# A change to a kernel

A Trainium2 kernel in raw Bass. Each change is traced through the code before it is run; then its result is given, and at the end why.

## The inputs

From the reference program:

~~~python
kernel_name = 'mk_conv_preact_d4_conv_nchw32_ce6e27'
~~~

The reference program's inputs, by name, type and shape:

~~~text
x: float32 [16, 32, 256, 256]
L0_conv_coeff_real: float32 [32, 32, 32, 32]
L0_conv_coeff_imag: float32 [32, 32, 32, 32]
L0_conv_proj: float32 [32, 32]
L1_conv_weights: float32 [4, 256, 256]
L1_conv_conv_w: float32 [32, 128]
L1_conv_conv_b: float32 [32]
L2_conv_w1: float32 [32, 128]
L2_conv_b1: float32 [128]
L2_conv_w2: float32 [128, 288]
L2_conv_b2: float32 [288]
L3_conv_mlp_w: float32 [1, 1]
L3_conv_mlp_b: float32 [1]
L3_conv_conv_w: float32 [32, 64, 1, 1]
L3_conv_conv_b: float32 [32]
L3_conv_convout_w: float32 [32, 2, 7, 7]
L3_conv_convout_b: float32 [32]
~~~

## The kernel

This version passes the check below. Parts that the changes do not touch are left out, as marked.

~~~python
from contextlib import ExitStack
import numpy as np
import concourse.bass as bass
from concourse import mybir
F32 = mybir.dt.float32
ALU = mybir.AluOpType
ACT = mybir.ActivationFunctionType
AX = mybir.AxisListType
P = 128
C = 32
H = W = 256
Q = P // C
# ... lines 13 to 22 left out
    def __init__(self, eng, sem, base=0):
        self.eng, self.sem, self.base, self.n = eng, sem, base, 0
# ... lines 25 to 28 left out
def phase_sem(nc, mem, name):
    handle = nc.alloc_semaphore(name=name)
    mem.sems.append(handle)
    return handle
def wait_alone(eng, sem, value, passed):
    eng.wait_ge(sem, value)
    eng.sem_inc(passed, 1)
# ... lines 36 to 44 left out
def loads(eng, sem, pairs):
    for dst, src in pairs:
        eng.dma_start(dst, src).then_inc(sem, 16)
# ... lines 48 to 57 left out
def setup_phase(nc, top, io, gates, x2_guard, t):
    with Phase(nc) as mem:
        sb = lambda n, s: mem.enter_context(nc.sbuf_tensor(n, s, F32))
# ... lines 61 to 66 left out
        with nc.Block() as block:
            @block.sync
            def _(sp):
                sp.dma_start(raw[:, :, :, :], io["scan_w"].rearrange("d (p l) k -> p d l k", p=P)).then_inc(s["raw"], 16)
                n = 6
                for dst, src, m in ((wd, "conv1_T", 4), (wm, "conv3_T", 2)):
                    for i in range(m):
                        sp.dma_start(dst[:, i, :], bass.AP(io[src].tensor, i * C * C, [[C, C], [0, Q], [1, C]])).then_inc(s["small"], 16)
                for name, src in (("bias1", "conv1_b"), ("bias3", "conv3_b"), ("bias_att", "att_b")):
                    sp.dma_start(t[name][:, :], bass.AP(io[src].tensor, 0, [[1, C], [0, Q], [1, 1]])).then_inc(s["small"], 16)
# ... lines 77 to 91 left out
            def _(dve):
# ... lines 93 to 95 left out
                for k, (dst, src, m) in enumerate(((t["w_dir"], wd, 4), (t["w_mix"], wm, 2))):
                    for i in range(m):
                        dve.tensor_tensor(dst[:, i, :].rearrange("p (o q) -> p o q", q=Q),
                                          src[:, i, :].unsqueeze(2).to_broadcast([P, C, Q]),
                                          t["quarter"][:, :].unsqueeze(1).to_broadcast([P, C, Q]), ALU.mult).then_inc(s["wide"], 1)
# ... lines 101 to 104 left out
            def _(act):
                act.wait_ge(s["raw"], 16)
                act.wait_ge(s["zeroed"], 2)
                for i in range(4):
                    fwd = i % 2 == 0
                    dst = sig[:, i, :, 1:H] if fwd else sig[:, i, :, 0:H - 1]
                    src = raw[:, i, :, 0:H - 1] if fwd else raw[:, i, :, 1:H]
                    last = act.activation(dst, src, ACT.Sigmoid)
                last.then_inc(s["sig"], 1)
def stats_from_rows(nc, top, tag, NB, bn, mask, norm):
    E = NB * C * 2
    with Phase(nc) as mem:
        sb = lambda n, s: mem.enter_context(nc.sbuf_tensor(tag + n, s, F32))
# ... lines 118 to 121 left out
        ps = mem.enter_context(nc.psum_tensor(tag + "ps", [P, E], F32))
# ... lines 123 to 125 left out
        with nc.Block() as block:
            @block.vector
            def _(dve):
# ... lines 129 to 132 left out
                ch.then(dve.tensor_reduce(mg[:, :], ps[:, :].rearrange("p (g e) -> p g e", e=4), AX.X, ALU.add))
                ch.then(dve.tensor_tensor(dev[:, :].rearrange("p (g e) -> p g e", e=4),
                                          mean_i.rearrange("p (g e) -> p g e", e=4),
                                          mg[:, :].unsqueeze(2).to_broadcast([P, NB * G, 4]), ALU.subtract))
# ... lines 137 to 140 left out
                ch.then(dve.tensor_reduce(vg[:, :], ps[:, :].rearrange("p (g e) -> p g e", e=4), AX.X, ALU.add))
                rstd_of(nc, dve, ch, s["root"], s["rooted"], vg[:, :], rg[:, :], tg[:, :])
                for k, v in enumerate((rg, mg)):
                    ch.then(dve.tensor_tensor(spread[:, k, :, :], v[:, :].rearrange("p (b g) -> p b g", g=G),
                                              mask.unsqueeze(1).to_broadcast([P, NB, G]), ALU.mult))
# ... lines 146 to 149 left out
            def _(pe):
                for k in range(2):
                    pe.wait_ge(s["feed"], k + 1)
                    src = mean_i if k == 0 else dev[:, :]
                    for n in range(0, E, 512):
                        m = min(512, E - n)
                        last = nc.tensor.matmul(ps[:, n:n + m], ones[:, :], src[:, n:n + m], start=True, stop=True)
# ... lines 157 to 161 left out
def stats_from_quarters(nc, top, tag, NB, mv, avg_in, avg_out, norm):
    with Phase(nc) as mem:
        sb = lambda n, s: mem.enter_context(nc.sbuf_tensor(tag + n, s, F32))
        dev = sb("dev", [P, NB])
        var, rs, tmp = sb("var", [P, NB]), sb("rs", [P, NB]), sb("tmp", [P, NB])
        ps = mem.enter_context(nc.psum_tensor(tag + "ps", [P, 3, 512], F32))
        s = {n: phase_sem(nc, mem, (tag + n)) for n in ("dve", "mm", "feed", "root", "rooted")}
        with nc.Block() as block:
            @block.vector
            def _(dve):
                ch = Chain(dve, s["dve"])
                dve.wait_ge(s["mm"], 1)
                ch.then(dve.tensor_copy(norm[:, :, 2], ps[:, 0, 0:NB]))
                ch.then(dve.tensor_tensor(dev[:, :], mv[:, :, 0], ps[:, 2, 0:NB], ALU.subtract))
# ... lines 176 to 179 left out
                ch.then(dve.tensor_copy(var[:, :], ps[:, 1, 0:NB]))
# ... lines 181 to 184 left out
            def _(pe):
                nc.tensor.matmul(ps[:, 2, 0:NB], avg_in[:, :], mv[:, :, 0], start=True, stop=True)
                nc.tensor.matmul(ps[:, 0, 0:NB], avg_out[:, :], mv[:, :, 0], start=True, stop=True).then_inc(s["mm"], 1)
                pe.wait_ge(s["feed"], 1)
                nc.tensor.matmul(ps[:, 1, 0:NB], avg_out[:, :], dev[:, :], start=True, stop=True).then_inc(s["mm"], 1)
# ... lines 190 to 195 left out
def spectrum_phase(nc, top, NB, x, io, bn, X):
    with Phase(nc) as mem:
        sb = lambda n, s: mem.enter_context(nc.sbuf_tensor("sp_" + n, s, F32))
# ... lines 199 to 207 left out
        sem = lambda n: phase_sem(nc, mem, ("sp_" + n))
# ... lines 209 to 212 left out
        def pipeline(eng, tile, turn, modes):
            def image(b, first):
                for k in range(NCG):
                    tile(b, k)
                    if k == 1 and not first:
                        modes(b - 1)
                    if k >= 1:
                        turn(b, k - 1)
                    elif not first:
                        turn(b - 1, NCG - 1)
            image(0, True)
            with eng.Fori(1, NB) as b:
                image(b, False)
            turn(NB - 1, NCG - 1)
            modes(NB - 1)
        with nc.Block() as block:
            @block.sync
            def _(sp):
                loads(sp, small, [(fh[:, :, :], io["dft_h"].rearrange("(t p) k -> p t k", p=P)),
                                  (fw[:, :, :, :], io["dft_w"].rearrange("(t p) a k -> p t a k", p=P)), (ident[:, :], io["ident"])])
                with sp.Fori(0, NB) as b:
# ... lines 234 to 241 left out
            def _(pe):
# ... lines 243 to 246 left out
                def tile(b, k):
                    pe.wait_ge(x_full[k], 32 * b + 32)
                    pe.wait_ge(b_copied, b * NCG + k + 1)
                    for m in range(2):
                        for h in range(2):
                            for t in range(2):
                                last = nc.tensor.matmul(psA[64 * t:64 * t + 64, k % 2, m, :].rearrange("p (e w) -> p e w", e=2), fh[:, h, :],
                                                        xin[:, k, h, 4 * m + t:4 * m + t + 3:2, :],
                                                        start=(h == 0), stop=(h == 1), tile_position=(0, 64 * t))
# ... lines 256 to 300 left out
            def _(dve):
                dve.sem_inc(x_free_dve, 4)
                with dve.Fori(0, NB) as b:
# ... lines 304 to 308 left out
def mixing_phase(nc, top, NB, io, X, norm, Y, maps):
# ... lines 310 to 312 left out
    with Phase(nc) as mem:
        sb = lambda n, s: mem.enter_context(nc.sbuf_tensor("mx_" + n, s, F32))
# ... lines 315 to 324 left out
        sem = lambda n: phase_sem(nc, mem, ("mx_" + n))
# ... lines 326 to 329 left out
        with nc.Block() as block:
            @block.sync
            def _(sp):
# ... lines 333 to 338 left out
                with sp.Fori(0, NG // 2) as pair:
# ... lines 340 to 346 left out
            def _(pool):
                pool.memset(zero[:, :], 0.0).then_inc(border, 1)
                pool.wait_ge(border, 1)
                with pool.Fori(0, NB) as b:
# ... lines 351 to 353 left out
            def _(dve):
# ... lines 355 to 360 left out
                with dve.Fori(0, NG // 2) as pair:
                    for u in range(2):
# ... lines 363 to 368 left out
                        dve.tensor_tensor(Xg[:, :, :], X[:, :, bass.ds(g * 64, 64)],
                                          norm[:, :, 0].unsqueeze(2).to_broadcast([P, NB, 64]), ALU.mult).then_inc(spread, 1)
# ... lines 371 to 376 left out
            def _(pe):
# ... lines 378 to 387 left out
                def modes(pair, u):
# ... lines 389 to 391 left out
                    for e in range(4):
                        pe.wait_ge(y_copied, g * 4 + e + 1)
                        for i in range(8):
                            k2 = 8 * e + i
                            W = W3[:, u, k2 // NQ, k2 % NQ, :, :].rearrange("p a o -> p (a o)")
# ... lines 397 to 401 left out
                with pe.Fori(0, NG // 2 - 1) as pair:
# ... lines 403 to 410 left out
            def _(act):
# ... lines 412 to 415 left out
                with act.Fori(0, NG // 2) as pair:
# ... lines 417 to 429 left out
def inverse_phase(nc, top, NB, x, io, Y, x1, bn):
    with Phase(nc) as mem:
        sb = lambda n, s: mem.enter_context(nc.sbuf_tensor("iv_" + n, s, F32))
# ... lines 433 to 439 left out
        sem = lambda n: phase_sem(nc, mem, ("iv_" + n))
        passed = sem("passed")
# ... lines 442 to 446 left out
        with nc.Block() as block:
            @block.sync
            def _(sp):
                loads(sp, small, [(eh[:, :], io["idft_h"]), (fw[:, :, :], io["idft_w"].rearrange("p (a w) -> p a w", a=2))])
                def load_modes(b, u):
                    for a in range(2):
                        for v in range(2):
                            row = (a ^ v) * 32
                            sp.dma_start(Yb[row:row + 32, u, :, v, :], Y[b, a].rearrange("o k l -> k o l")).then_inc(y_full[u], 16)
# ... lines 456 to 465 left out
                if NB > 2:
                    with sp.Fori(1, NB // 2) as pair:
# ... lines 468 to 472 left out
            def _(pool):
                with pool.Fori(0, NB // 2) as pair:
                    for u in range(2):
                        for k in range(NCG):
                            slot = u * NCG + k
                            wait_alone(pool, x_done, (pair * 2 + u) * NCG + k + 1, passed)
# ... lines 479 to 483 left out
            def _(pe):
# ... lines 485 to 495 left out
                def image(b, u, final):
                    pe.wait_ge(z_copied, b * 8 + 10)
                    for op in range(C // 2):
                        pe.wait_ge(added, b * 16 + op + 1)
                        for h in range(2):
                            last = nc.tensor.matmul(psI[:, (2 * op) % 4 + h, :, :].rearrange("p o w -> p (o w)"), Z[:, u, op, h * P:(h + 1) * P],
                                                    fw[:, :, :].rearrange("p o w -> p (o w)"), start=True, stop=True)
                        last.then_inc(i_ready, 1)
                        if op % 2 == 1 and not final:
                            rows(b + 1, 1 - u, op // 2)
                for n in range(8):
                    rows(0, 0, n)
                if NB > 2:
                    with pe.Fori(0, NB // 2 - 1) as pair:
                        for u in range(2):
                            image(pair * 2 + u, u, False)
                for u in range(2):
                    image(NB - 2 + u, u, u == 1)
            @block.scalar
            def _(act):
                act.sem_inc(z_copied, 2)
                with act.Fori(0, NB // 2) as pair:
# ... lines 518 to 524 left out
            def _(dve):
# ... lines 526 to 529 left out
                def image(pair, u):
                    b = pair * 2 + u
                    for k in range(NCG):
                        slot = u * NCG + k
                        dve.wait_ge(x_full[slot], pair * 32 + 32)
                        for i in range(CG // 2):
                            op = k * (CG // 2) + i
                            dve.wait_ge(i_ready, b * 16 + op + 18)
                            bank = (2 * op) % 4
                            xs = xin[:, slot, 2 * i:2 * i + 2, :, :]
                            dve.tensor_tensor(xs, xs, psI[:, bank:bank + 2, :, :].rearrange("p h c w -> p c h w"), ALU.add).then_inc(added, 1)
                        dve.wait_ge(added, b * 16 + (k + 1) * (CG // 2) + 2)
                        for c in range(CG):
                            last = dve.bn_stats(bn[:, b, k * CG + c, :], xin[:, slot, c, :, :])
                        last.then_inc(x_done, 1)
                negate(0, 0)
                if NB > 2:
                    with dve.Fori(0, NB // 2 - 1) as pair:
                        negate(pair, 1)
                        image(pair, 0)
                        negate(pair + 1, 0)
                        image(pair, 1)
                negate(NB // 2 - 1, 1)
                for u in range(2):
                    image(NB // 2 - 1, u)
# ... lines 555 to 568 left out
        last = dve.tensor_tensor_scan(flat(M[:, d, :], r), flat(gate[d], r), flat(S[:, d, :], r), 0.0, ALU.mult, ALU.min)
# ... lines 570 to 574 left out
def mix_directions(nc, ps, S, M, w_pos, w_neg, first, extra=None):
    for k in range(LE // 512):
        e = slice(k * 512, (k + 1) * 512)
        out = ps[:, k, :]
# ... lines 579 to 588 left out
def vertical_phase(nc, top, NB, x1, gates, t, norm, pb):
    with Phase(nc) as mem:
        sb = lambda n, s: mem.enter_context(nc.sbuf_tensor("ve_" + n, s, F32))
        img = sb("img", [P, 2, H, QR])
        xn, gt = sb("xn", [P, 2, LE]), sb("gate", [P, 4, 2, LE])
        S, M = sb("S", [P, 2, 2, LE]), sb("M", [P, 2, 2, LE])
        coef = sb("coef", [P, 2, 3])
        ps = mem.enter_context(nc.psum_tensor("ve_ps", [P, 4, 2, 512], F32))
        sem = lambda n: phase_sem(nc, mem, ("ve_" + n))
        img_full, img_out = [sem(f"img_full{i}") for i in range(2)], [sem(f"img_out{i}") for i in range(2)]
        gate_full = [sem(f"gate_full{i}") for i in range(4)]
        coef_ready, xn_ready, step, mixed, evac = sem("coef_ready"), sem("xn_ready"), sem("step"), sem("mixed"), sem("evac")
# ... lines 601 to 606 left out
        with nc.Block() as block:
            @block.sync
            def _(sp):
# ... lines 610 to 614 left out
                def image(b, u, first, last):
                    for k in range(NCH):
                        sp.wait_ge(step, (b * NCH + k) * 8 + 16)
                        load_gates((k + 3) % 4, (k + 3) % NCH)
                        if not first and k in STORE_AT:
                            sp.wait_ge(evac, b * NCH + 4)
                            move(sp, b - 1, STORE_AT.index(k), 1 - u, True, img_out[1 - u])
                        if not last and k in LOAD_AT:
                            if not first:
                                sp.wait_ge(img_out[1 - u], (b + u) * 32)
                            move(sp, b + 1, LOAD_AT.index(k), 1 - u, False, img_full[1 - u])
# ... lines 626 to 629 left out
                image(0, 0, True, False)
                image(1, 1, False, False)
                if NB > 4:
                    with sp.Fori(1, NB // 2 - 1) as pair:
                        for u in range(2):
                            image(pair * 2 + u, u, False, False)
                image(NB - 2, 0, False, False)
                image(NB - 1, 1, False, True)
                sp.wait_ge(evac, NB * NCH + 4)
# ... lines 639 to 645 left out
            def _(act):
                act.sem_inc(evac, 4)
                def unload(b, u, j):
                    act.wait_ge(mixed, b * NCH + j + 3)
                    act.activation(img[:, u, :, j * LN:(j + 1) * LN].rearrange("p h l -> p l h"),
                                   ps[:, j % 4, :, :].rearrange("p k (l r) -> p (k l) r", r=H), ACT.Copy).then_inc(evac, 1)
                def image(b, u, first):
                    if not first:
                        act.wait_ge(mixed, b * NCH)
                    act.activation(coef[:, u, :], norm[:, b, :], ACT.Copy).then_inc(coef_ready, 1)
                    act.wait_ge(coef_ready, b + 1)
                    act.wait_ge(img_full[u], b * 32 + (64 - 32 * u))
                    for k in range(NCH):
                        act.wait_ge(step, (b * NCH + k) * 8 + 8)
                        act.activation(xn[:, k % 2, :].rearrange("p (l r) -> p l r", r=H),
                                       img[:, u, :, k * LN:(k + 1) * LN].rearrange("p h l -> p l h"),
                                       ACT.Identity, scale=coef[:, u, 0:1], bias=coef[:, u, 1:2]).then_inc(xn_ready, 1)
                        if k >= 2:
                            unload(b, u, k - 2)
                        elif not first:
                            unload(b - 1, 1 - u, NCH - 2 + k)
                image(0, 0, True)
                image(1, 1, False)
                with act.Fori(1, NB // 2) as pair:
                    for u in range(2):
                        image(pair * 2 + u, u, False)
# ... lines 672 to 674 left out
            def _(dve):
                dve.sem_inc(step, 16)
                with dve.Fori(0, NB // 2) as pair:
# ... lines 678 to 685 left out
            def _(pe):
                pe.sem_inc(mixed, 2)
                with pe.Fori(0, NB) as b:
                    for k in range(NCH):
                        n = b * NCH + k
                        pe.wait_ge(step, n * 8 + 24)
                        pe.wait_ge(evac, n + 1)
                        mix_directions(nc, ps[:, k % 4, :, :], S[:, k % 2, :, :], M[:, k % 2, :, :],
                                       t["w_dir"], t["w_neg"], 2).then_inc(mixed, 1)
def horizontal_phase(nc, top, NB, x1, pb, gates, t, norm, x2, mv):
    with Phase(nc) as mem:
        sb = lambda n, s: mem.enter_context(nc.sbuf_tensor("ho_" + n, s, F32))
# ... lines 698 to 700 left out
        S, M = sb("S", [P, 2, 2, LE]), sb("M", [P, 2, 2, LE])
# ... lines 702 to 704 left out
        ps = mem.enter_context(nc.psum_tensor("ho_ps", [P, 4, 2, 512], F32))
        sem = lambda n: phase_sem(nc, mem, ("ho_" + n))
        passed = sem("passed")
# ... lines 708 to 711 left out
        xn_ready, step, mixed, evac, added, stat, agg_done = (sem("xn_ready"), sem("step"), sem("mixed"), sem("evac"), sem("added"), sem("stat"), sem("agg"))
        part = lambda a, b, k: a[b].rearrange("c (q r) w -> (c q) (r w)", q=Q)[:, k * LE:(k + 1) * LE]
        with nc.Block() as block:
            @block.sync
            def _(sp):
# ... lines 717 to 721 left out
                def image(b, first):
                    for k in range(NCH):
                        if first and k % (NCH // GP) == 0:
                            load_gates(k // (NCH // GP))
                        sp.wait_ge(stat, b * NCH + k + 1)
                        sp.dma_start(x_in[:, k % 4, :], part(x1, b, k)).then_inc(x_full[k % 4], 16)
                        sp.wait_ge(mixed, b * NCH + k + 1)
                        sp.dma_start(pb_in[:, k % 2, :, :], pb[b].rearrange("c s q r l -> (c s) q (r l)")[:, :, k * LN * QR:(k + 1) * LN * QR]).then_inc(pb_full[k % 2], 16)
                image(0, True)
                with sp.Fori(1, NB) as b:
                    image(b, False)
            @block.scalar
            def _(act):
                act.sem_inc(evac, 4)
# ... lines 736 to 741 left out
                def rectify(b, k):
# ... lines 743 to 746 left out
                    act.activation(y[:, k % 2, :], ps[:, k % 4, :, :].rearrange("p k n -> p (k n)"), ACT.Relu,
                                   bias=t["bias1"][:, 0:1]).then_inc(evac, 1)
                def image(b, first):
                    act.wait_ge(xn_ready, b * NCH + 1)
                    act.activation(coef[:, :], norm[:, b, :], ACT.Copy).then_inc(coef_ready, 1)
                    act.wait_ge(coef_ready, b + 1)
                    for k in range(NCH):
                        n = b * NCH + k
                        act.wait_ge(x_full[k % 4], b * (4 * NCH) + 16 * (k // 4 + 1))
                        act.wait_ge(step, n * 8 + 8)
                        act.activation(xn[:, k % 2, :], x_in[:, k % 4, :], ACT.Identity,
                                       scale=coef[:, 0:1], bias=coef[:, 1:2]).then_inc(xn_ready, 1)
                        if k >= 3:
                            store(b, k - 3)
                        elif not first:
                            store(b - 1, NCH - 3 + k)
                        if k >= 2:
                            rectify(b, k - 2)
                        elif not first:
                            rectify(b - 1, NCH - 2 + k)
                image(0, True)
                with act.Fori(1, NB) as b:
                    image(b, False)
# ... lines 770 to 776 left out
            def _(dve):
# ... lines 778 to 780 left out
                def add(b, k):
                    m = b * NCH + k
                    dve.wait_ge(evac, m + 5)
# ... lines 784 to 790 left out
                def aggregate(b):
                    wait_alone(dve, stat, b * NCH + NCH + 4, passed)
# ... lines 793 to 795 left out
                def image(b, first):
                    for k in range(NCH):
                        n = b * NCH + k
                        if first and k % (NCH // GP) == 0:
                            dve.wait_ge(gate_full[k // (NCH // GP)], 32)
                        dve.wait_ge(xn_ready, n + 2)
                        dve.wait_ge(mixed, n + 1)
                        scan_chunk(dve, n, xn[:, k % 2, :], [gt[:, d, k * LE:(k + 1) * LE] for d in range(2)],
                                   S[:, k % 2, :, :], M[:, k % 2, :, :], step)
                        if k >= 2:
                            add(b, k - 2)
                        elif not first:
                            add(b - 1, NCH - 2 + k)
                            if k == 1:
                                aggregate(b - 1)
                image(0, True)
                with dve.Fori(1, NB) as b:
                    image(b, False)
                for k in (NCH - 2, NCH - 1):
                    add(NB - 1, k)
                aggregate(NB - 1)
            @block.tensor
            def _(pe):
                pe.sem_inc(mixed, 2)
                with pe.Fori(0, NB) as b:
                    for k in range(NCH):
                        n = b * NCH + k
                        pe.wait_ge(step, n * 8 + 24)
                        pe.wait_ge(pb_full[k % 2], b * (8 * NCH) + 16 * (k // 2 + 1))
                        pe.wait_ge(evac, n + 1)
                        mix_directions(nc, ps[:, k % 4, :, :], S[:, k % 2, :, :], M[:, k % 2, :, :],
                                       t["w_dir"], t["w_neg"], 0, (t["ident"][:, :], pb_in[:, k % 2, :, :].rearrange("p q (r l) -> p r q l", l=QR))).then_inc(mixed, 1)
RT = 4
RE = RT * W
TAPS = 9
def kernels_phase(nc, top, NB, mv, norm, io, kern, shift, mean, avg):
    with Phase(nc) as mem:
        sb = lambda n, s: mem.enter_context(nc.sbuf_tensor("kn_" + n, s, F32))
        w1, b1 = sb("w1", [P, P]), sb("b1", [P, 1])
        w2, b2, ones = sb("w2", [P, C * TAPS]), sb("b2", [1, C * TAPS]), sb("ones", [1, NB])
        w2q, b2q = sb("w2q", [P, TAPS, Q, C]), sb("b2q", [1, TAPS, Q, C])
        turn = sb("turn", [P, P])
        pooled, hid = sb("pooled", [P, NB]), sb("hid", [P, NB])
        rs, total = sb("rs", [P, NB]), sb("total", [P, NB])
        ps = mem.enter_context(nc.psum_tensor("kn_ps", [P, 4, 512], F32))
        s = {n: phase_sem(nc, mem, ("kn_" + n)) for n in ("small", "dve", "pooled", "mm", "hid", "wide")}
        with nc.Block() as block:
            @block.sync
            def _(sp):
                loads(sp, s["small"], [
                    (w1[:, :], bass.AP(io["mlp_w1"].tensor, 0, [[P, C], [0, Q], [1, P]])),
                    (b1[:, :], io["mlp_b1"]), (w2[:, :], io["mlp_w2"]), (b2[:, :], io["mlp_b2"]),
                    (turn[:, :], io["cq_to_qc"]), (avg[0][:, :], io["avg_jc"]), (avg[1][:, :], io["avg_jc_cq"])])
            @block.vector
            def _(dve):
                ch = Chain(dve, s["dve"])
                dve.wait_ge(s["small"], 112)
                dve.memset(ones[:, :], 1.0).then_inc(s["wide"], 1)
                for q in range(Q):
                    for src, dst in ((w2, w2q), (b2, b2q)):
                        dve.tensor_copy(dst[:, :, q, :], src[:, :].rearrange("p (c t) -> p t c", t=TAPS)).then_inc(s["wide"], 1)
                ch.then(dve.tensor_tensor(pooled[:, :], mv[:, :, 0], norm[:, :, 2], ALU.subtract))
                ch.then(dve.scalar_tensor_tensor(pooled[:, :], pooled[:, :], 1.0 / Q, norm[:, :, 0], ALU.mult, ALU.mult))
                dve.sem_inc(s["pooled"], 1)
                dve.wait_ge(s["mm"], 2)
                ch.then(dve.tensor_copy(mean[:, :], ps[:, 1, 0:NB]))
                ch.then(dve.tensor_copy(rs[:, :], ps[:, 2, 0:NB]))
                dve.wait_ge(s["mm"], 3)
                ch.then(dve.tensor_tensor(kern[:, :, :], ps[:, 3, 0:TAPS * NB].rearrange("p (t b) -> p b t", t=TAPS),
                                          rs[:, :].unsqueeze(2).to_broadcast([P, NB, TAPS]), ALU.mult))
                ch.then(dve.tensor_reduce(total[:, :], kern[:, :, :], AX.X, ALU.add))
                ch.then(dve.scalar_tensor_tensor(shift[:, :], total[:, :], -1.0, mean[:, :], ALU.mult, ALU.mult))
                ch.then(dve.tensor_scalar(kern[:, :, 4], kern[:, :, 4], 1.0, None, ALU.add))
            @block.tensor
            def _(pe):
                pe.wait_ge(s["small"], 112)
                pe.wait_ge(s["pooled"], 1)
                nc.tensor.matmul(ps[:, 0, 0:NB], w1[:, :], pooled[:, :], start=True, stop=True).then_inc(s["mm"], 1)
                nc.tensor.matmul(ps[:, 1, 0:NB], turn[:, :], norm[:, :, 2], start=True, stop=True)
                nc.tensor.matmul(ps[:, 2, 0:NB], turn[:, :], norm[:, :, 0], start=True, stop=True).then_inc(s["mm"], 1)
                pe.wait_ge(s["hid"], 1)
                pe.wait_ge(s["wide"], 9)
                for n in range(TAPS):
                    out = ps[:, 3, n * NB:(n + 1) * NB]
                    nc.tensor.matmul(out, w2q[:, n, :, :].rearrange("p q c -> p (q c)"), hid[:, :], start=True, stop=False)
                    last = nc.tensor.matmul(out, b2q[:, n, :, :].rearrange("p q c -> p (q c)"), ones[:, :], start=False, stop=True)
                last.then_inc(s["mm"], 1)
            @block.scalar
# ... lines 884 to 902 stand in the diff
        sem = lambda n: phase_sem(nc, mem, ("dw_" + n))
# ... lines 904 to 941 stand in the diff
                        dve.wait_ge(agg_done, 2 * b + 1)
                    for q in range(Q):
                        last = dve.bn_stats(bns[:, s * Q + q, :], out[:, s % 4, q, :])
                    last.then_inc(stat, 1)
                def aggregate(b):
                    wait_alone(dve, stat, b * NS + NS + 4, passed)
# ... lines 948 to 994 stand in the diff
                for done in o_out:
                    act.sem_inc(done, 64)
                with act.Fori(0, NB // 2) as pair:
                    for u in range(2):
                        b = pair * 2 + u
                        act.wait_ge(evac, b * NS + 2)
# ... lines 1001 to 1007 stand in the diff
                                           ACT.Identity, bias=bias[:, u, :]).then_inc(evac, 1)
                            act.wait_ge(evac, b * NS + s + 3)
                            for j in range(4):
                                dst = bass.AP(x3.tensor, b * (C * HW) + (8 * s + 2 * j) * W, [[HW, C], [QR * W, Q], [1, 512]])
                                act.dma_start(dst, out[C * j:C * j + C, s % 4, :, :]).then_inc(o_out[s % 4], 16)
                for done in o_out:
                    act.wait_ge(done, NB * (16 * NS) + 64)
def gate_phase(nc, top, NB, x3, io, t, norm, fs, maps):
    NT = QR // RT
    with Phase(nc) as mem:
        sb = lambda n, s: mem.enter_context(nc.sbuf_tensor("ga_" + n, s, F32))
        x_in, xn, prod, f = sb("x_in", [P, 4, RE]), sb("xn", [P, 4, RE]), sb("prod", [P, 2, RE]), sb("f", [P, 4, RE])
        rmax, rsum = sb("rmax", [P, 2, RT // 2, W]), sb("rsum", [P, 2, RT // 2, W])
        pmax, psumm, gate = sb("pmax", [P, 2, RE // 4]), sb("psum", [P, 2, RE // 4]), sb("gate", [P, 2, RE // 4])
        coef = sb("coef", [P, 3])
        ca = sb("ca", [2 * C, 2, 512])
        cmT = sb("cmT", [P, 2, Q, QR])
        cm = sb("cm", [P, 2, 2, P])
        psF = mem.enter_context(nc.psum_tensor("ga_psF", [P, 2, 512], F32))
        psT = mem.enter_context(nc.psum_tensor("ga_psT", [P, 2, RT, P], F32))
        psC = mem.enter_context(nc.psum_tensor("ga_psC", [2 * C, 512], F32))
        psM = mem.enter_context(nc.psum_tensor("ga_psM", [P, 2, 2, P], F32))
        sem = lambda n: phase_sem(nc, mem, ("ga_" + n))
        x_full = [sem(f"x_full{i}") for i in range(4)]
        f_out, ca_out = [sem(f"f_out{i}") for i in range(4)], [sem(f"ca_out{i}") for i in range(2)]
        coef_ready, xn_ready, pool_step, sig, gated = sem("coef_ready"), sem("xn_ready"), sem("pool_step"), sem("sig"), sem("gated")
        conved, f_ready, turned, maxed, ca_ready, cm_turned, cm_ready, cm_out = (sem("conved"), sem("f_ready"), sem("turned"), sem("maxed"),
                                                                               sem("ca_ready"), sem("cm_turned"), sem("cm_ready"), sem("cm_out"))
        part = lambda a, b, k: a[b].rearrange("c (q r) w -> (c q) (r w)", q=Q)[:, k * RE:(k + 1) * RE]
        plane = MAPW * 2 * MAPW
        def lagged(b, k, lag, first):
            j = k - lag
            if 0 <= j < NT:
                return b, j
            return (b - 1, NT + j) if j < 0 and not first else None
        def steps(eng, step, flush):
            for k in range(NT):
                step(0, k, True)
            with eng.Fori(1, NB) as b:
                for k in range(NT):
                    step(b, k, False)
            for k in range(NT, NT + flush):
                step(NB - 1, k, False)
        with nc.Block() as block:
            @block.sync
            def _(sp):
                with sp.Fori(0, NB) as b:
                    for k in range(NT):
                        sp.wait_ge(xn_ready, b * NT + k + 1)
                        sp.dma_start(x_in[:, k % 4, :], part(x3, b, k)).then_inc(x_full[k % 4], 16)
            @block.scalar
            def _(act):
                act.sem_inc(xn_ready, 4)
                act.sem_inc(ca_ready, 2)
                act.sem_inc(f_ready, 1)
                act.sem_inc(cm_ready, 1)
                act.sem_inc(sig, 2)
                act.sem_inc(cm_out, 32)
                for out, n in [(o, 16) for o in f_out] + [(o, 32) for o in ca_out]:
                    act.sem_inc(out, n)
                def step(b, k, first):
                    if k == 0:
                        act.wait_ge(xn_ready, b * NT + 4)
                        act.activation(coef[:, :], norm[:, b, :], ACT.Copy).then_inc(coef_ready, 1)
                        act.wait_ge(coef_ready, b + 1)
                    if k < NT:
                        act.wait_ge(x_full[k % 4], b * (4 * NT) + 16 * (k // 4 + 1))
                        act.wait_ge(conved, b * NT + k + 1)
                        act.activation(xn[:, k % 4, :], x_in[:, k % 4, :], ACT.Identity,
                                       scale=coef[:, 0:1], bias=coef[:, 1:2]).then_inc(xn_ready, 1)
                    at = lagged(b, k, 1, first)
                    if at:
                        m, j = at[0] * NT + at[1], at[1]
                        act.wait_ge(pool_step, 5 * m + 5)
                        act.wait_ge(gated, m + 1)
                        act.activation(gate[:, j % 2, :], psumm[:, j % 2, :], ACT.Sigmoid,
                                       scale=t["mlp"][:, 0:1], bias=t["mlp"][:, 1:2]).then_inc(sig, 1)
                    at = lagged(b, k, 3, first)
                    if at:
                        m, j = at[0] * NT + at[1], at[1]
                        act.wait_ge(conved, m + 5)
# ... lines 1089 to 1120 left out
            def _(dve):
                dve.sem_inc(gated, 2)
                dve.sem_inc(maxed, 1)
                def step(b, k, first):
# ... lines 1125 to 1141 left out
                    if at:
                        m, j = at[0] * NT + at[1], at[1]
                        dve.wait_ge(sig, m + 3)
                        dve.wait_ge(conved, m + 3)
                        for e in range(2):
                            src = xn[:, j % 4, :].rearrange("p (r e w) -> p r e w", e=2, w=W)[:, :, e, :]
                            dst = prod[:, j % 2, :].rearrange("p (r e w) -> p r e w", e=2, w=W)[:, :, e, :]
                            g = gate[:, j % 2, :].rearrange("p (r w) -> p r w", r=RT // 2).unsqueeze(3).to_broadcast([P, RT // 2, W // 2, 2])
                            last = dve.tensor_tensor(dst.rearrange("p r (w f) -> p r w f", f=2), src.rearrange("p r (w f) -> p r w f", f=2), g, ALU.mult)
# ... lines 1151 to 1163 left out
            def _(pe):
                pe.sem_inc(conved, 4)
                pe.sem_inc(turned, 1)
                pe.sem_inc(cm_turned, 1)
                def step(b, k, first):
                    if k < NT:
# ... lines 1170 to 1175 left out
                        last.then_inc(conved, 1)
                    at = lagged(b, k, 1, first)
                    if at:
# ... lines 1179 to 1185 left out
                        for h in range(2):
                            last = nc.tensor.matmul(psC[h * C:(h + 1) * C, :], t["chan_mean"][:, :], f[:, j % 4, h * 512:(h + 1) * 512],
                                                    start=True, stop=True, tile_position=(0, h * C))
# ... lines 1189 to 1198 left out
def attention_phase(nc, top, NB, x3, io, t, fs, maps, y):
# ... lines 1200 to 1203 left out
    with Phase(nc) as mem:
        sb = lambda n, s: mem.enter_context(nc.sbuf_tensor("at_" + n, s, F32))
# ... lines 1206 to 1209 left out
        ps = mem.enter_context(nc.psum_tensor("at_ps", [P, 2, 4, 512], F32))
        sem = lambda n: phase_sem(nc, mem, ("at_" + n))
        zeroed, small, widened, conved, sig, scaled, done = sem("zeroed"), sem("small"), sem("widened"), sem("conved"), sem("sig"), sem("scaled"), sem("done")
# ... lines 1213 to 1216 left out
        with nc.Block() as block:
            @block.sync
            def _(sp):
# ... lines 1220 to 1229 left out
                with sp.Fori(0, NB) as b:
                    for k in range(NT):
                        sp.wait_ge(conved, b * NT + k + 1)
# ... lines 1233 to 1241 left out
            def _(pe):
                pe.wait_ge(widened, 4)
                pe.sem_inc(conved, 4)
                with pe.Fori(0, NB) as b:
                    for k in range(NT):
                        pe.wait_ge(r_full[k % 4], b * (32 * NT) + 128 * (k // 4 + 1))
                        pe.wait_ge(sig, b * NT + k + 1)
                        for h in range(4):
                            for p in range(4):
                                last = nc.tensor.matmul(ps[:, k % 2, h, :].rearrange("p (r w) -> p r w", w=W), w[:, p, :],
                                                        rows[:, k % 4, 2 * h:2 * h + 2, 2 * p:2 * p + W], start=(p == 0), stop=(p == 3))
                        last.then_inc(conved, 1)
            @block.scalar
            def _(act):
# ... lines 1256 to 1261 left out
                def image(b, first):
                    for k in range(NT):
                        if k >= 1:
                            store(b, k - 1)
                        elif not first:
                            store(b - 1, NT - 1)
                        act.wait_ge(conved, b * NT + k + 5)
                        act.wait_ge(scaled, b * NT + k + 1)
                        act.activation(a[:, k % 2, :], ps[:, k % 2, :, :].rearrange("p h n -> p (h n)"), ACT.Sigmoid,
                                       bias=t["bias_att"][:, 0:1]).then_inc(sig, 1)
                image(0, True)
                with act.Fori(1, NB) as b:
                    image(b, False)
# ... lines 1275 to 1278 left out
            def _(dve):
                dve.memset(wa[:, :, :], 0.0).then_inc(zeroed, 1)
                dve.wait_ge(small, 16 * 29)
                for p in range(4):
                    dve.tensor_tensor(w[:, p, :].rearrange("p (o q) -> p o q", q=Q), wa[:, p, :].unsqueeze(2).to_broadcast([P, C, Q]),
                                      quarter[:, :].unsqueeze(1).to_broadcast([P, C, Q]), ALU.mult).then_inc(widened, 1)
                dve.sem_inc(scaled, 2)
                with dve.Fori(0, NB) as b:
# ... lines 1287 to 1293 left out
def program(nc, NB, io, y, upto=9):
# ... lines 1295 to 1303 left out
    with ExitStack() as top:
# ... lines 1305 to 1334 left out
        with ExitStack() as dyn:
            kern = dyn.enter_context(nc.sbuf_tensor("kern", [P, NB, TAPS], F32))
# ... lines 1337 to 1347 left out
def constants():
# ... lines 1349 to 1355 left out
    out = {
# ... lines 1357 to 1359 left out
        "idft_w": np.kron(np.eye(2), inv_w),
        "ident": np.eye(P),
# ... lines 1362 to 1368 left out
        "eye_qc": np.concatenate([np.eye(C)] * Q),
# ... lines 1370 to 1395 left out
    NB = arrays["x"].shape[0]
# ... lines 1397 to 1400 left out
~~~

## The check

Each version is built for the chip and then run in the instruction-level simulator with its race detector on. The run must end, and the outputs must be finite and agree with the reference within bounds. A version can fail by a data race, a semaphore race, a deadlock, NaN or inf, wrong values, a read of memory that it has not written, or a refusal by the build. The simulator fills memory that was never written with NaN and refuses most reads of bytes that still belong to an earlier tile.

## Change 1, to the kernel above

~~~diff
--- before.py
+++ after.py
@@ -884,19 +884,19 @@
             def _(act):
                 act.wait_ge(s["mm"], 1)
                 act.activation(hid[:, :], ps[:, 0, 0:NB], ACT.Relu, bias=b1[:, 0:1]).then_inc(s["hid"], 1)
-RD = 16
+RD = 8
 ND = QR // RD
-SD = RD // 8
+SLOTS = 2
 PITCH = 264
 COL = 4
 def depthwise_phase(nc, top, NB, x2, kern, shift, mean, io, x3, mv):
-    NS = ND * SD
+    NS = ND
     with Phase(nc) as mem:
         sb = lambda n, s: mem.enter_context(nc.sbuf_tensor("dw_" + n, s, F32))
-        tile = sb("tile", [P, ND, RD + 2, PITCH])
+        tile = sb("tile", [P, SLOTS, RD + 2, PITCH])
         out = sb("out", [P, 4, Q, 512])
         eye = sb("eye", [P, C])
-        diag = sb("diag", [P, 2, TAPS, C])
+        diag = sb("diag", [P, TAPS, C])
         bias = sb("bias", [P, 2, 1])
         bns, agg = sb("bns", [P, NS * Q, 6]), sb("agg", [P, 2])
         ps = mem.enter_context(nc.psum_tensor("dw_ps", [P, 2, Q, 512], F32))
@@ -904,38 +904,44 @@
         passed, pe_passed = sem("passed"), sem("pe_passed")
         small, diag_ready, padded, conved, evac, stat = sem("small"), sem("diag_ready"), sem("padded"), sem("conved"), sem("evac"), sem("stat")
         agg_done, bias_ready = sem("agg"), sem("bias_ready")
-        t_full, o_out = [sem(f"t_full{i}") for i in range(ND)], [sem(f"o_out{i}") for i in range(4)]
+        t_full, o_out = [sem(f"t_full{i}") for i in range(SLOTS)], [sem(f"o_out{i}") for i in range(4)]
         with nc.Block() as block:
             @block.sync
             def _(sp):
                 loads(sp, small, [(eye[:, :], io["eye_qc"])])
                 with sp.Fori(0, NB) as b:
                     for k in range(ND):
-                        sp.wait_ge(conved, b * NS + (k + 1) * SD)
+                        sp.wait_ge(conved, b * NS + k + 1)
                         for q in range(Q):
                             r0 = 1 if (q, k) == (0, 0) else 0
                             r1 = RD + 1 if (q, k) == (Q - 1, ND - 1) else RD + 2
                             src = bass.AP(x2.tensor, (b * C * HW) + W + (q * QR + k * RD + r0 - 1) * W,
                                           [[HW, C], [W, r1 - r0], [1, W]])
-                            sp.dma_start(tile[C * q:C * q + C, k, r0:r1, COL:COL + W], src).then_inc(t_full[k], 16)
+                            sp.dma_start(tile[C * q:C * q + C, k % SLOTS, r0:r1, COL:COL + W], src).then_inc(t_full[k % SLOTS], 16)
             @block.vector
             def _(dve):
                 dve.wait_ge(small, 16)
                 dve.sem_inc(stat, 4)
                 dve.sem_inc(agg_done, 1)
-                def weigh(b, u):
-                    dve.wait_ge(conved, b * NS + 1)
-                    dve.tensor_tensor(diag[:, u, :, :], eye[:, :].unsqueeze(1).to_broadcast([P, TAPS, C]),
+                def weigh(b):
+                    wait_alone(dve, conved, b * NS + SLOTS, passed)
+                    dve.tensor_tensor(diag[:, :, :], eye[:, :].unsqueeze(1).to_broadcast([P, TAPS, C]),
                                       kern[:, b, :].unsqueeze(2).to_broadcast([P, TAPS, C]), ALU.mult).then_inc(diag_ready, 1)
                 def pad(b, k):
-                    wait_alone(dve, conved, b * NS + (k + 1) * SD, passed)
+                    u = k % SLOTS
+                    wait_alone(dve, conved, b * NS + k + 1, passed)
                     m = mean[:, bass.ds(b, 1)]
+                    edges = [tile[:, u, :, COL - 1:COL + W + 1:W + 1]]
+                    fill = [m.unsqueeze(2).to_broadcast([P, RD + 2, 2])]
                     if k == 0:
-                        dve.tensor_copy(tile[0:C, 0, 0, COL:COL + W], m[0:C, :].to_broadcast([C, W])).then_inc(padded, 1)
+                        edges.append(tile[0:C, u, 0, COL:COL + W])
+                        fill.append(m[0:C, :].to_broadcast([C, W]))
                     if k == ND - 1:
-                        dve.tensor_copy(tile[P - C:P, k, RD + 1, COL:COL + W], m[P - C:P, :].to_broadcast([C, W])).then_inc(padded, 1)
-                    sides = tile[:, k, :, COL - 1:COL + W + 1:W + 1]
-                    dve.tensor_copy(sides, m.unsqueeze(2).to_broadcast([P, RD + 2, 2])).then_inc(padded, 1)
+                        edges.append(tile[P - C:P, u, RD + 1, COL:COL + W])
+                        fill.append(m[P - C:P, :].to_broadcast([C, W]))
+                    dve.tensor_copy(edges[0], fill[0]).then_inc(padded, 1)
+                    if k in (0, ND - 1):
+                        dve.tensor_copy(edges[1], fill[1]).then_inc(padded, 1)
                 def count(b, s):
                     dve.wait_ge(evac, b * NS + s + 3)
                     if s == 0:
@@ -948,47 +954,36 @@
                     dve.bn_aggr(agg[:, :], bns[:, :, :].rearrange("p n s -> p (n s)")).then_inc(agg_done, 1)
                     dve.wait_ge(agg_done, 2 * b + 2)
                     dve.tensor_copy(mv[:, b, :], agg[:, :]).then_inc(agg_done, 1)
-                def image(b, u, last):
+                with dve.Fori(0, NB) as b:
+                    weigh(b)
+                    for k in range(SLOTS):
+                        pad(b, k)
                     for k in range(ND):
-                        if k < 2:
-                            pad(b, k + 2)
-                        elif not last:
-                            if k == 2:
-                                weigh(b + 1, 1 - u)
-                            pad(b + 1, k - 2)
-                        for s in range(SD):
-                            count(b, k * SD + s)
+                        count(b, k)
+                        if k + SLOTS < ND:
+                            pad(b, k + SLOTS)
                     aggregate(b)
-                weigh(0, 0)
-                for k in range(2):
-                    pad(0, k)
-                with dve.Fori(0, NB // 2 - 1) as pair:
-                    for u in range(2):
-                        image(pair * 2 + u, u, False)
-                for u in range(2):
-                    image(NB - 2 + u, u, u == 1)
             @block.tensor
             def _(pe):
-                pe.sem_inc(conved, NS)
-                with pe.Fori(0, NB // 2) as pair:
-                    for u in range(2):
-                        b = pair * 2 + u
-                        pe.wait_ge(diag_ready, b + 1)
-                        for k in range(ND):
-                            pe.wait_ge(t_full[k], b * (16 * Q) + 16 * Q)
-                            pe.wait_ge(padded, b * (ND + 2) + (ND + 2 if k == ND - 1 else k + 2))
-                            for s in range(SD):
-                                wait_alone(pe, evac, b * NS + k * SD + s + 1, pe_passed)
-                                for n in range(TAPS):
-                                    dy, dx = n // 3, n % 3
-                                    for j in range(4):
-                                        for q in range(Q):
-                                            row = 8 * s + 2 * j + dy
-                                            last = nc.tensor.matmul(ps[C * j:C * j + C, s, q, :].rearrange("p (r w) -> p r w", w=W),
-                                                                    diag[C * q:C * q + C, u, n, :],
-                                                                    tile[C * q:C * q + C, k, row:row + 2, COL - 1 + dx:COL - 1 + dx + W],
-                                                                    start=(n == 0), stop=(n == TAPS - 1), tile_position=(C * q, C * j))
-                                last.then_inc(conved, 1)
+                pe.sem_inc(conved, SLOTS)
+                with pe.Fori(0, NB) as b:
+                    pe.wait_ge(diag_ready, b + 1)
+                    with pe.Fori(0, ND // SLOTS) as two:
+                        for u in range(SLOTS):
+                            n = b * ND + two * SLOTS + u
+                            pe.wait_ge(t_full[u], b * (16 * Q * ND // SLOTS) + two * (16 * Q) + 16 * Q)
+                            pe.wait_ge(padded, b * (ND + 2) + two * SLOTS + (u + 2))
+                            wait_alone(pe, evac, n + 1, pe_passed)
+                            for tap in range(TAPS):
+                                dy, dx = tap // 3, tap % 3
+                                for j in range(4):
+                                    for q in range(Q):
+                                        row = 2 * j + dy
+                                        last = nc.tensor.matmul(ps[C * j:C * j + C, u, q, :].rearrange("p (r w) -> p r w", w=W),
+                                                                diag[C * q:C * q + C, tap, :],
+                                                                tile[C * q:C * q + C, u, row:row + 2, COL - 1 + dx:COL - 1 + dx + W],
+                                                                start=(tap == 0), stop=(tap == TAPS - 1), tile_position=(C * q, C * j))
+                            last.then_inc(conved, 1)
             @block.scalar
             def _(act):
                 act.sem_inc(evac, 2)
@@ -1001,7 +996,7 @@
                         act.activation(bias[:, u, :], shift[:, bass.ds(b, 1)], ACT.Copy).then_inc(bias_ready, 1)
                         act.wait_ge(bias_ready, b + 1)
                         for s in range(NS):
-                            act.wait_ge(conved, b * NS + NS + s + 1)
+                            act.wait_ge(conved, b * NS + SLOTS + s + 1)
                             act.wait_ge(o_out[s % 4], b * (16 * NS) + 64 * (s // 4 + 1))
                             act.wait_ge(stat, b * NS + s + 1)
                             act.activation(out[:, s % 4, :, :].rearrange("p q n -> p (q n)"), ps[:, s % 2, :, :].rearrange("p q n -> p (q n)"),
~~~

### Trace

1. The hunks in order.
 - Constants: `RD` 16 to 8, so with QR = H / Q rows per quarter (256/4 = 64) `ND` goes 4 to 8. `SD` goes, `SLOTS = 2` arrives, and `NS` stays 8.
 - Buffers: `tile` goes from 4 slots of 18 rows to 2 slots of 10 rows. `diag` loses its double buffer. `t_full` has 2 semaphores.
 - Sync: the `conved` wait and the slot index `k % SLOTS`.
 - Vector: `weigh`, `pad` (write order changed to sides first, then border row) and the image loop.
 - Tensor: initial `conved` count 2, nested `Fori`, new waits on `t_full`, `padded` and `evac`, PSUM half `u`.
 - Scalar: `conved` wait offset from `NS` to `SLOTS`.

2. Count of `conved`. `pe.sem_inc(conved, SLOTS)` starts it at 2, and each chunk adds 1, so after chunk n (n = 8b + k) it is n+3. Sync waits `b * NS + k + 1` = n+1, which means chunk n-2 is done. Chunks 0 and 1 pass at 1 and 2. Chunk 2 waits 3, met by chunk 0, the former user of slot 0. Chunk 8 waits 9, met by chunk 6, again slot 0. Loads cannot overwrite a slot still being read. Closed.

3. Count of `t_full`. Each chunk issues four DMAs of 16, which is 64, and four chunks per image use a slot, which is 256. The PE wait is `b * (16 * Q * ND // SLOTS) + two * (16 * Q) + 16 * Q`: b=0, two=0 gives 64; two=3 gives 256; b=1, two=0 gives 320. Every value is the full total for that slot. Can a later load's partial increments fill an earlier wait? The next load of the slot is gated by `conved` of the chunk that waited, so all four DMAs have landed by then. Closed.

4. Single `diag`. `weigh(b)` waits `b * NS + SLOTS` = 8b+2, which is the value after chunk 8b-1, so the last reader of image b-1 is done. PE waits `diag_ready` at b+1, one increment per image. Write and read are ordered both ways. The operands `eye` and `kern` are used as before, and `small` reaches 16 before the first use.

5. PSUM. `ps[..., u, q, :]` uses one bank per (u, q), eight in all. Row tiles q write different banks; column tiles j write different partitions. `wait_alone(pe, evac, n + 1, pe_passed)`: `evac` starts at 2 and is m+3 after chunk m, so n+1 means chunk n-2 has been evacuated from half u. Scalar waits `b * NS + SLOTS + s + 1` = n+3, chunk n done. The half `s % 2` equals u. No bank is shared between a PE write and a scalar read. Taps accumulate with `start=(tap == 0)`: a group of nine occupies each bank and quadrant, and groups of different j lie in different quadrants, which the Trainium skill's PSUM page calls independent. Closed.

6. Deadlock question for the vector loop. `pad(b, 0)` and `pad(b, 1)` precede `count(b, 0)`, which waits `evac` 8b+3, the evacuation of chunk 0; that chunk needs only pad 0, its load and `diag`. `count(b, k)` then precedes `pad(b, k + 2)`, which waits for chunk k to be done. After `count(b, 7)`, `aggregate` waits for its own statistics, then `weigh(b+1)` waits for chunk 7 done. No cycle appears.

7. Sides and DMA columns. The DMA writes columns 4 to 259; the sides are columns 3 and 260. Row 0 of partitions 0 to 31 at k=0 is skipped by the load (`r0 = 1`); row 9 of partitions 96 to 127 at k=7 is skipped (`r1 = RD + 1`). Both are left to `pad`. Disjoint bytes, so no write conflict there.

8. Count of `padded`. `pad` increments twice for k=0, once for k=1 to 6 and twice for k=7, in total 10 = ND+2 per image. Cumulative values after each chunk in image 0: 2, 3, 4, 5, 6, 7, 8, 10.
 The PE wait is `b * (ND + 2) + two * SLOTS + (u + 2)`, where two*2+u = k, so it is 10b + k + 2.
 k=0 gives 2, both writes of the first chunk. k=1 gives 3. k=4 gives 6. k=6 gives 8. k=7 gives 9, while both writes of chunk 7 are complete only at 10.
 The removed code had `ND + 2 if k == ND - 1 else k + 2`, the special case that covered this.

9. Which write is uncovered? In `pad(b, 7)`, `dve.tensor_copy(edges[0], fill[0])` is the sides copy and raises `padded` from 8 to 9. Then `dve.tensor_copy(edges[1], fill[1])` writes `tile[P - C:P, 1, RD + 1, COL:COL + W]`, partitions 96 to 127, slot 1, row 9, and raises it to 10. PE can pass at 9 before that second copy is complete.
 PE reads those bytes: with j=3 and dy=2, `row` = 8, so `tile[C * q:C * q + C, u, row:row + 2, ...]` covers rows 8 and 9, and q=3 covers partitions 96 to 127.

10. Does another edge order the border copy before that read? The `t_full[1]` wait depends on sync, which depends on `conved` of chunk 5, not on the vector engine's second copy. `evac` at n+1 = 8 depends on the scalar evacuation of chunk 5. That evacuation waits `stat` at n+1 = 6, count of chunk 1, earlier than pad 7. `diag_ready` is older still. PE's own chunk 6 needs only `padded` 8. Nothing PE waits on follows `edges[1]`. The write and the read are unordered in every image.

11. Is it a never-written read instead? Slot 1, row 9 of partitions 96 to 127 was filled by the loads of chunks 1, 3 and 5, so a too-early read gives a stale finite row rather than NaN. If the copy lands in time, the values are right; the missing order remains. The wait value itself is met by one engine's increments in sequence, so it is no semaphore race.

12. Remaining places: `count` and `aggregate` keep 8 chunks per image, so `bns`, `stat` and `o_out` totals hold. The tile's two slots of 10 rows are smaller than before, so space shrinks. The copies stay within one quadrant start per operand and write SBUF; the matmul keeps legal tile positions.

13. Forecast: the only fault found is the `padded` wait of the last chunk, short by one, leaving the bottom border row's vector write unordered with the tensor engine's read. This missing edge exists on every schedule, so a race detector should report it in the first image, before any value comparison.

Verdict before the run: it fails with a data race (chance of passing: 4 in 100).

### Result

The version failed with a data race.

~~~text
RaceCondition: Single-core race (core 0)
READ(dw_tile) without proper synchronization with prior op WRITE(dw_tile) which is DVE instruction #6409, but this READ is only synchronized with DVE instructions through #6408.
Prior Instruction I-8736 : DVE TensorCopy out=[dt.float32@dw_tile_set+511900:[[5280, 32], [1, 256]]] in=[dt.float32@mean_set:R[DVE_tmp_8741][[16, 32], [0, 256]]]  update:S[dw_padded]++1
Current Instruction I-9077 :  PE Matmult out=[dt.float32@dw_ps_set+396800:[[4096, 32], [1, 512]]] in=[dt.float32@dw_tile_set+511635:[[5280, 32], [264, 2], [1, 256]], dt.float32@dw_diag_set+27840:[[288, 32], [1, 32]]] start_tensor_calc=False stop_tensor_calc=False tile_size=(32, 32) tile_position=(96, 96) 
~~~

## Trying a fix

Steps 8 and 9 found this. DVE #6409, `I-8736`, is the `edges[1]` copy of chunk 7 and #6408 the sides copy. `I-9077`, at `tile_position=(96, 96)`, reads the border row. One `padded` increment per chunk, after its last copy, makes the wait linear in `two`.

~~~diff
--- before.py
+++ after.py
@@ -940,7 +940,8 @@
                         edges.append(tile[P - C:P, u, RD + 1, COL:COL + W])
                         fill.append(m[P - C:P, :].to_broadcast([C, W]))
-                    dve.tensor_copy(edges[0], fill[0]).then_inc(padded, 1)
+                    last = dve.tensor_copy(edges[0], fill[0])
                     if k in (0, ND - 1):
-                        dve.tensor_copy(edges[1], fill[1]).then_inc(padded, 1)
+                        last = dve.tensor_copy(edges[1], fill[1])
+                    last.then_inc(padded, 1)
                 def count(b, s):
                     dve.wait_ge(evac, b * NS + s + 3)
@@ -973,5 +974,5 @@
                             n = b * ND + two * SLOTS + u
                             pe.wait_ge(t_full[u], b * (16 * Q * ND // SLOTS) + two * (16 * Q) + 16 * Q)
-                            pe.wait_ge(padded, b * (ND + 2) + two * SLOTS + (u + 2))
+                            pe.wait_ge(padded, b * ND + two * SLOTS + (u + 1))
                             wait_alone(pe, evac, n + 1, pe_passed)
                             for tap in range(TAPS):
~~~

After chunk n, `padded` is n+1, exactly what the tensor engine now waits for, in every image. The increment follows both copies in the vector queue, a pattern `count` already uses with `last.then_inc`. The risk is that the sides copy of chunks 0 and 7 no longer signals by itself; the message's "through #6408" suggests that order on one engine counts. Buffers are unchanged, and the other waits recount cleanly, so a hidden second fault is unlikely. Chance of passing: 92 in 100.

The patched version passed the check.

The run confirms that one increment after a chunk's last copy, with the matching wait, orders both copies before the matmuls; the patched version was not run on a chip. It cures the fault and gives up nothing the tensor engine could use: chunks 0 and 7 need both their copies anyway. Both edits were tested only together. The printed code shows no other `padded` wait to mend.

## Why change 1 failed

The deciding rule is in the code and the message: a wait must be no lower than the count after the last write that its reader needs, unless another edge orders that write before the read. In the first kernel, `ND + 2 if k == ND - 1 else k + 2` made the last chunk wait for both of its copies. The page "Trainium Architecture — The Big Picture" of the Trainium skill says that engines synchronize only through semaphores, so a chip can read a stale row too (not run).

The trace in hindsight. The forecast of a data race was right. Step 8 decided it by listing the cumulative `padded` values against the wait, step 9 named the write and the read, and step 10 excluded other edges; the message bears out all three. It does not name the image that was caught. The trace named no second fault, and the patched version passed with only the `padded` count and wait changed.

To carry over. When a change touches the increments of a counting semaphore or the formula of its wait, list the cumulative count for every chunk, the first and the last included. Check that each wait is no lower than the count after the last write that its reader needs, or that another edge orders that write.
